# A change to a kernel

A Trainium2 kernel in raw Bass. Each change is traced through the code before it is run; then its result is given, and at the end why.

## The inputs

From the reference program:

~~~python
kernel_name = 'mk_lm_tower_d2_tok_ids256_r4_342f4c'
~~~

The reference program's inputs, by name, type and shape:

~~~text
x: int32 [32, 256]
L0_tok_W: float32 [50257, 64]
L0_attn_ln_g: float32 [64]
L0_attn_ln_b: float32 [64]
L0_attn_Wp: float32 [64, 64]
L0_attn_bp: float32 [64]
L0_attn_Wcf: float32 [64, 64]
L0_attn_bcf: float32 [64]
L0_attn_Wcb: float32 [64, 64]
L0_attn_bcb: float32 [64]
L0_attn_Wdbc_f: float32 [64, 48]
L0_attn_Wdt_f: float32 [16, 64]
L0_attn_bdt_f: float32 [64]
L0_attn_Alog_f: float32 [64, 16]
L0_attn_D_f: float32 [64]
L0_attn_Wdbc_b: float32 [64, 48]
L0_attn_Wdt_b: float32 [16, 64]
L0_attn_bdt_b: float32 [64]
L0_attn_Alog_b: float32 [64, 16]
L0_attn_D_b: float32 [64]
L0_ffn_router_w: float32 [8, 64]
L0_ffn_w1: float32 [8, 64, 64]
L0_ffn_b1: float32 [8, 64]
L0_ffn_w2: float32 [8, 64, 64]
L0_ffn_b2: float32 [8, 64]
L1_attn_ln_gamma: float32 [64]
L1_attn_ln_beta: float32 [64]
L1_attn_W_qkv: float32 [768, 64]
L1_attn_W_gate: float32 [256, 64]
L1_attn_b_gate: float32 [256]
L1_attn_W_final: float32 [64, 256]
L1_attn_b_final: float32 [64]
L1_ffn_weight: float32 [1, 8, 64, 64]
L1_ffn_proj_w: float32 [8, 64]
L1_ffn_proj_b: float32 [8]
L1_ffn_scale: float32 [1, 1, 64]
~~~

## The kernel

This version passes the check below. Parts that the changes do not touch are left out, as marked.

~~~python
from contextlib import ExitStack
import concourse.bass as bass
from concourse import mybir
F32 = mybir.dt.float32
BF16 = mybir.dt.bfloat16
I32 = mybir.dt.int32
U16 = mybir.dt.uint16
ALU = mybir.AluOpType
ACT = mybir.ActivationFunctionType
AX = mybir.AxisListType
P = 128
D = 64
SEQ = 256
BATCH = 32
GROUPS = 8
N = 512
TILES = 8
STATES = 16
DT_RANK = 16
EXPERTS = 8
HEADS = 8
HEAD_DIM = 32
EPS = 1e-5
STATE0, STATE_DT = 44, 2.5
ATT0, ATT_DT = 2, 1.7
ATT1 = ATT0 + ATT_DT * 34
BIN0, BIN_DT = ATT1 + 8, 0.7
PREP0 = 58
TAIL0 = 126
END = BIN0 + 15 + BIN_DT * (D + 2) + 1
SOFTPLUS_CAP = 40.0
RING = 3
RING_S = 4
_WIDTHS = [
# ... lines 35 to 45 left out
NCONST = _at
class Signal:
    def __init__(self, sem, per, seed=0):
        self.sem, self.per, self.seed = sem, per, seed
    def __call__(self, g, k):
        return self.sem, g * self.per + (k + self.seed)
def weave(*stages):
    at = [(next(s), i) for i, s in enumerate(stages)]
    while at:
        slot, i = min(at)
        at.remove((slot, i))
        following = next(stages[i], None)
        if following is not None:
            at.append((max(following, slot), i))
def iterations(fori, scan, experts, attention):
    weave(scan(0))
    weave(scan(1), experts(0))
    with fori(2, GROUPS) as i:
        weave(scan(i), experts(i - 1), attention(i - 2))
    weave(experts(GROUPS - 1), attention(GROUPS - 2))
    weave(attention(GROUPS - 1))
def not_first(g):
    return not isinstance(g, int) or g > 0
def bcast(ap, n):
    p, m = ap.shape
    return ap.unsqueeze(2).to_broadcast([p, m, n])
def build_tower(nc, table, ids, consts, selectors, ones_sel, w_exp, out):
    with ExitStack() as ctx:
        def sb(name, shape, dt=F32):
            return ctx.enter_context(nc.sbuf_tensor(name, shape, dt))
        signals = {}
        def sig(name, per, seed=0):
            s = Signal(ctx.enter_context(nc.semaphore(name)), per, seed)
            signals[name] = s
            return s
        cst = sb("cst", [P, NCONST])
        def C(name, i=0, w=None, rows=P):
            at, width = COL[name]
            w = width if w is None else w
            return cst[0:rows, at + i * w:at + (i + 1) * w]
# ... lines 86 to 89 left out
        idx_all = sb("idx_all", [P, (GROUPS + 1) * TILES], I32)
        idx = sb("idx", [P, TILES], I32)
        negA = sb("negA", [P, 2 * STATES])
        Wdt = sb("Wdt", [P, 2, P])
        half_bg = sb("half_bg", [P, 2])
        half_Wf = sb("half_Wf", [P, 2, D])
        emb = sb("emb", [P, N])
        hM = sb("hM", [P, N])
        hB = sb("hB", [P, N])
        stM = sb("stM", [P, 8, TILES])
        z1 = sb("z1", [P, N])
        um = sb("um", [P, 2, N])
        u = sb("u", [P, 2, N])
        r1 = um[0:96, :, :].rearrange("p j n -> p (j n)")
        SX = sb("SX", [96, 2, 2 * N], BF16)
# ... lines 105 to 108 left out
        hs = sb("hs", [P, 2, N])
        hi, mid = (bx[0:96, j, :].bitcast(BF16) for j in range(2))
        pC = sb("pC", [P, RING, N])
        xnF = pC[:, 0, :]
        xcM, sqM = pC[:, 1, :], pC[:, 2, :]
        xlM, xnM = sqM, xcM
        acc = sb("acc", [P, 2, N])
        th, sy, mF = pC, bx, hs[:, 0, :]
        hR = sb("hR", [P, N])
        xcR, sqR = sb("xcR", [P, N]), sb("sqR", [P, N])
        xR, xnR = sqR, xcR
        stR = sb("stR", [P, 8, TILES])
        aF = sb("aF", [P, N])
        nF = sb("nF", [P, N])
        rt = sb("rt", [P, 7, TILES * EXPERTS])
        rs8 = sb("rs8", [P, 9, TILES])
        comb = sb("comb", [P, TILES * EXPERTS])
        cT = nF[0:16, :]
# ... lines 127 to 138 left out
        nmx = sb("nmx", [P, RING_S, 2])
        rsum = sb("rsum", [P, RING_S, 2])
        rinv = sb("rinv", [P, RING_S, 2])
        prob = sb("prob", [P, RING_S, 2, SEQ])
        vs = sb("vs", [P, RING_S, 2, HEAD_DIM])
        xb = xcS[:, 0:N // 2].bitcast(BF16)
        G = xcS[0:96, N // 2:N].bitcast(BF16)
        sg = prob[:, :, 0, :].bitcast(BF16)
        outT = hS
        banks = [ctx.enter_context(nc.psum_tensor(f"ps{i}", [P, N], F32)) for i in range(8)]
        mb, eb, bb = ([b[:, :] for b in x] for x in (banks[0:2], banks[2:4], banks[4:8]))
        loaded = sig("loaded", 0)
        prepared = sig("prepared", 0)
        emb_landed = sig("emb_landed", 16 * TILES)
        idx_copied = sig("idx_copied", 1)
        emb_used = sig("emb_used", 1)
        chain_m, chain_e, chain_s = sig("chain_m", 3), sig("chain_e", 24), sig("chain_s", 2)
        ln_xc = [sig(f"ln_xc{i}", 1) for i in range(4)]
        ln_sq = [sig(f"ln_sq{i}", 1) for i in range(4)]
        ln_var = [sig(f"ln_var{i}", 1) for i in range(4)]
        ln_rs = [sig(f"ln_rs{i}", 6 if i in (0, 2) else 2) for i in range(4)]
        xl_ready = sig("xl_ready", 1)
        xn_ready = sig("xn_ready", 1)
        hM_ready = sig("hM_ready", 1)
        xnT_ready = sig("xnT_ready", 1)
        xnF_ready = sig("xnF_ready", 1)
        z1p_ready = sig("z1p_ready", 1)
        z1_ready = sig("z1_ready", 1)
        upre_ready = sig("upre_ready", 2)
# ... lines 168 to 192 left out
        h1_ready = sig("h1_ready", 1)
# ... lines 194 to 240 left out
        hR_done = sig("hR_done", 1)
        out_ready = sig("out_ready", 1)
        stored = sig("stored", 16, seed=16)
        LOADS = 5
        PREP_V = 3 + 3 + 8 * 6 + 1
        PREPARED = 1 + 1 + PREP_V
        block = ctx.enter_context(nc.Block())
        @block.sync
        def _(sp):
            sp.dma_start(idx_all[:, :], ids).then_inc(loaded.sem, 16)
            sp.dma_start(cst[:, :], consts).then_inc(loaded.sem, 16)
            sp.dma_start(sel[:, :, :].bitcast(U16), selectors).then_inc(loaded.sem, 16)
            sp.dma_start(ones_w[:, :, :].bitcast(U16), ones_sel).then_inc(loaded.sem, 16)
            sp.dma_start(kz[0:96, 0:8, :], w_exp).then_inc(loaded.sem, 16)
            sp.sem_inc(stored.sem, 16)
            def scan(g):
                yield 0
            def experts(g):
                yield 80
                for i in range(4):
                    sp.wait_ge(*pjA_done(g, 4 + i + 1))
                    if not_first(g):
                        sp.wait_ge(*sc_ready(g - 1, 32))
                    for r in range(4):
                        rows = slice(32 * r, 32 * r + 32)
                        sp.dma_start(kz[rows, 4 * i + r, :], kF[rows, i, :]).then_inc(kz_landed.sem, 16)
            def attention(g):
                yield END + 3
                sp.wait_ge(*out_ready(g, 1))
                start = g * P
                sp.dma_start(out[bass.ds(start, P), :], outT[:, :]).then_inc(stored.sem, 16)
            iterations(sp.Fori, scan, experts, attention)
            sp.wait_ge(*stored(GROUPS, 0))
            sp.wait_ge(*emb_landed(GROUPS + 1, 0))
        @block.gpsimd
        def _(pool):
            def gather(k):
                pool.indirect_dma_start(emb[:, k * D:(k + 1) * D], None, table,
                                        bass.IndirectOffsetOnAxis(ap=idx[:, k:k + 1], axis=0)
                                        ).then_inc(emb_landed.sem, 16)
            def root(g, i, st):
                var, rs, t, v2, r2 = (st[:, j, :] for j in range(1, 6))
                done = ln_rs[i]
                pool.wait_ge(*ln_var[i](g, 1))
                pool.tensor_tensor(t, var, C("eps64"), ALU.add).then_inc(done.sem, 1)
                pool.wait_ge(*done(g, 1))
                pool.tensor_tensor(rs, t, C("mhalf"), ALU.pow).then_inc(done.sem, 1)
                if done.per == 6:
                    pool.wait_ge(*done(g, 2))
                    pool.tensor_tensor(t, rs, rs, ALU.mult).then_inc(done.sem, 1)
                    pool.wait_ge(*done(g, 3))
                    pool.tensor_tensor(v2, t, var, ALU.mult).then_inc(done.sem, 1)
                    pool.wait_ge(*done(g, 4))
                    pool.tensor_tensor(v2, v2, C("eps"), ALU.add).then_inc(done.sem, 1)
                    pool.wait_ge(*done(g, 5))
                    pool.tensor_tensor(r2, v2, C("mhalf"), ALU.pow).then_inc(done.sem, 1)
            def normalise_again(g, i, xn, x, st):
                def tiles(ap):
                    return ap.rearrange("p (k d) -> p k d", k=TILES)
                pool.wait_ge(*ln_rs[i](g, 6))
                return pool.tensor_tensor(tiles(xn), tiles(x), bcast(st[:, 5, :], D), ALU.mult)
            pool.wait_ge(loaded.sem, 16 * LOADS)
            pool.tensor_copy(idx[:, :], idx_all[:, 0:TILES]).then_inc(idx_copied.sem, 1)
            pool.wait_ge(idx_copied.sem, 1)
            for k in range(TILES):
                gather(k)
            def scan(g):
                yield 0
                pool.wait_ge(*emb_landed(g, 16 * TILES))
                pool.wait_ge(*emb_used(g, 1))
                pool.tensor_copy(idx[:, :], idx_all[:, bass.ds(g * TILES + TILES, TILES)]).then_inc(idx_copied.sem, 1)
                yield 4.5
                pool.wait_ge(*idx_copied(g, 2))
                root(g, 0, stM)
                yield 8
                pool.wait_ge(*xl_ready(g, 1))
                normalise_again(g, 0, xnM, xlM, stM).then_inc(xn_ready.sem, 1)
                yield 10
                pool.tensor_tensor(hM[:, :], hM[:, :], xlM, ALU.add).then_inc(hM_ready.sem, 1)
                for k in range(TILES):
                    yield 14 + 3 * k
                    gather(k)
                yield STATE0 + 4
                pool.wait_ge(*delta_ready(g, 2))
                pool.tensor_tensor(du[:, 1, :], delta[:, 1, :], u[:, 1, :], ALU.mult).then_inc(du_b_ready.sem, 1)
                for d in range(2):
                    for n in range(STATES):
                        k = d * STATES + n
                        yield STATE0 + STATE_DT * k + 2.5
                        if n == 0:
                            pool.wait_ge(*acc_init(g, d + 1))
                        pool.wait_ge(*p_done(g, k + 1))
                        if n:
                            pool.wait_ge(*acc_done(g, k))
                        pool.tensor_tensor(acc[:, d, :], acc[:, d, :], pC[:, k % RING, :], ALU.add
                                           ).then_inc(acc_done.sem, 1)
            def experts(g):
                yield 4.5
                root(g, 1, stR)
                yield 10
                pool.wait_ge(*xm_ready(g, 1))
                pool.tensor_tensor(hR[:, :], hR[:, :], xR[:, :], ALU.add).then_inc(hm_ready.sem, 1)
                yield PREP0 + 4
                root(g, 2, stR)
                yield PREP0 + 8
                pool.wait_ge(*xa_ready(g, 1))
                normalise_again(g, 2, xnR[:, :], xR[:, :], stR).then_inc(xaa_ready.sem, 1)
                yield PREP0 + 9
                pool.tensor_tensor(hR[:, :], hR[:, :], xR[:, :], ALU.add).then_inc(hR_done.sem, 1)
            def attention(g):
                yield 0
                pool.wait_ge(*pjV_done(g, 4))
                for w in range(32):
                    sb_, a, r = w // 8, w // 4 % 2, w % 4
                    s, b = divmod(sb_, 2)
                    h = 4 * b + r
                    yield ATT0 + ATT_DT * w + 3.2
                    pool.wait_ge(*exp_done(g, 2 * w + 2))
                    if w >= RING_S:
                        pool.wait_ge(*ot_done(g, w - RING_S + 1))
                    pool.tensor_tensor(rinv[:, w % RING_S, :], rsum[:, w % RING_S, :], C("mone"), ALU.pow
                                       ).then_inc(rinv_ready.sem, 1)
                    pool.wait_ge(*rinv_ready(g, w + 1))
                    v = vT[:, 2 * s + a, :].rearrange("p (c m) -> p c m", c=2)[:, :, h * HEAD_DIM:(h + 1) * HEAD_DIM]
                    pool.tensor_tensor(vs[:, w % RING_S, :, :], v, bcast(rinv[:, w % RING_S, :], HEAD_DIM), ALU.mult
                                       ).then_inc(vs_ready.sem, 1)
                yield BIN0 + 4
                root(g, 3, stS)
            iterations(pool.Fori, scan, experts, attention)
        @block.tensor
        def _(pe):
            def flip(dst, src):
                for k in range(4):
                    i = pe.transpose(dst[:, k * P:(k + 1) * P], src[:, k * P:(k + 1) * P], ident)
                return i
            def mm(dst, lhsT, rhs, start=True, stop=True):
                return pe.matmul(dst, lhsT, rhs, start=start, stop=stop)
            def scan(g):
                yield 13.5
                pe.wait_ge(*xn_ready(g, 1))
                flip(mb[0], xnM).then_inc(xnT_ready.sem, 1)
                yield 16.5
                pe.wait_ge(*xnF_ready(g, 1))
                mm(mb[1], C("Wp"), xnF).then_inc(z1p_ready.sem, 1)
                for d in range(2):
                    yield 19 + d
                    if d == 0:
                        pe.wait_ge(*z1_ready(g, 1))
                    mm(mb[d], C("Wc", d, 128), z1[:, :]).then_inc(upre_ready.sem, 1)
                for d in range(2):
                    yield 27 + 5 * d
                    if d:
                        pe.wait_ge(*r1_ready(g, 1))
                    else:
                        pe.wait_ge(*u_ready(g, 2))
                    for j in range(2):
                        i = mm(mb[j][0:96, :], C("Wx", 2 * d + j, 96), u[:, d, :])
                    i.then_inc(xp_ready.sem, 1)
                for d in range(2):
                    yield 36.5 + d
                    pe.wait_ge(*r1_ready(g, 2))
                    mm(mb[d], Wdt[:, d, :], u[:, d, :]).then_inc(dpre_ready.sem, 1)
                for k in range(2 * STATES):
                    d, n = divmod(k, STATES)
                    yield STATE0 + STATE_DT * k - (1.7 if k else 1)
                    if k == 0:
                        pe.wait_ge(*delta_ready(g, 2))
                    else:
                        pe.wait_ge(*bx_done(g, k))
                    if n == 0:
                        pe.wait_ge(*sx_ready(g, d + 1))
                    mm(mb[0], sel[:, n, :], SX[:, d, 0:N]).then_inc(b_ready.sem, 1)
                    yield STATE0 + STATE_DT * k
                    if k:
                        pe.wait_ge(*p_done(g, k))
                    mm(mb[1], sel[:, n, :], SX[:, d, N:2 * N]).then_inc(c_ready.sem, 1)
                yield TAIL0 + 3
                pe.wait_ge(*m_ready(g, 1))
                flip(mb[0], mF).then_inc(mT_ready.sem, 1)
            def experts(g):
                def hidden(v):
                    if v == 1:
                        pe.wait_ge(*ls_ready(g, 1))
                    if v >= 2:
                        pe.wait_ge(*ge_ready(g, v - 1))
                    mm(eb[v % 2], C("W1", v, 128), aF[:, :]).then_inc(hp_ready.sem, 1)
                def spread(v):
                    ep, s = divmod(v, 2)
# ... lines 429 to 500 left out
            def attention(g):
# ... lines 502 to 543 left out
                pe.wait_ge(*xfF_ready(g, 2))
                mm(bb[1][0:96, :], C("proj"), aS[:, :]).then_inc(gp_ready.sem, 1)
                def expand(w):
                    if w >= 3:
                        pe.wait_ge(*sg_ready(g, w - 2))
                    o = 16 * (w % 4) + w // 4
                    mm(bb[w % 3], Wt[:, o, :], G).then_inc(w_ready.sem, 1)
                def reduce(w):
                    q, j = w % 4, w // 4
# ... lines 553 to 569 left out
            mm(mb[0][:, 0:P], C("dt_in", 0, 128, 32), C("dt_out", 0, 128, 32))
            mm(mb[1][:, 0:P], C("dt_in_b", 0, 128, 32), C("dt_out", 1, 128, 32)).then_inc(prepared.sem, 1)
            pe.wait_ge(prepared.sem, PREPARED)
            iterations(pe.Fori, scan, experts, attention)
        @block.scalar
        def _(act):
            def square(g, i, dst, src):
                act.wait_ge(*ln_xc[i](g, 1))
                act.activation(dst, src, ACT.Square).then_inc(ln_sq[i].sem, 1)
            def softplus_log(g, i):
                act.wait_ge(*um_ready(g, i + 1))
                act.activation(um[:, i % 2, :], um[:, i % 2, :], ACT.Exp).then_inc(se_ready.sem, 1)
                act.wait_ge(*se_ready(g, i + 1))
                act.activation(um[:, i % 2, :], um[:, i % 2, :], ACT.Ln, bias=1.0).then_inc(sl_ready.sem, 1)
            def scan(g):
                yield 0
                act.preload_act_table_set("natural_log_exp_and_others")
                yield 2.5
                square(g, 0, sqM, xcM)
                yield 15
                act.wait_ge(*xnT_ready(g, 1))
                act.activation(xnF, mb[0], ACT.Identity, bias=C("ln_b"), scale=C("ln_g")
                               ).then_inc(xnF_ready.sem, 1)
                yield 18
                act.wait_ge(*z1p_ready(g, 1))
                act.activation(z1[:, :], mb[1], ACT.Identity, bias=C("bp")).then_inc(z1_ready.sem, 1)
                for d in range(2):
                    yield 22.5 + 1.5 * d
                    softplus_log(g, d)
                for d in range(2):
                    yield 28.5 + 5 * d
                    act.wait_ge(*xp_ready(g, d + 1))
                    for j in range(2):
                        i = act.activation(hi[:, j * N:(j + 1) * N], mb[j][0:96, :], ACT.Copy)
                    i.then_inc(hi_ready.sem, 1)
                    yield 31.5 + 5 * d
                    act.wait_ge(*r1_ready(g, d + 1))
                    act.activation(mid, r1, ACT.Copy).then_inc(mid_ready.sem, 1)
                for d in range(2):
                    yield 39 + 1.5 * d
                    softplus_log(g, 2 + d)
                for k in range(2 * STATES):
                    d, n = divmod(k, STATES)
                    yield STATE0 + STATE_DT * k - 2
                    if n == 0:
                        act.wait_ge(*delta_ready(g, d + 1))
                    if n >= RING:
                        act.wait_ge(*h_done(g, k - RING + 1))
                    cols = slice(1, SEQ) if d == 0 else slice(0, SEQ - 1)
                    src = delta[:, d, :].rearrange("p (a t) -> p a t", a=2)[:, :, cols]
                    dst = dA[:, d, n % RING, :].rearrange("p (a t) -> p a t", a=2)[:, :, cols]
                    act.activation(dst, src, ACT.Exp, scale=negA[:, k:k + 1]).then_inc(dA_ready.sem, 1)
                yield TAIL0
                act.wait_ge(*acc_done(g, 2 * STATES))
                for d, src in enumerate((acc[:, 0, :], acc[:, 1, :], z1[:, :])):
                    act.activation(th[:, d, :], src, ACT.Tanh, scale=0.5).then_inc(th_ready.sem, 1)
            def experts(g):
                yield 2.5
                square(g, 1, sqR[:, :], xcR[:, :])
                yield 10.5
                act.wait_ge(*xmT_ready(g, 1))
                act.activation(aF[:, :], eb[0], ACT.Copy).then_inc(xmF_ready.sem, 1)
                def hidden():
                    for v in range(8):
# ... lines 634 to 645 left out
                act.wait_ge(*mo_mm(g, 8))
                act.activation(aF[:, :], eb[1], ACT.Copy).then_inc(moF_ready.sem, 1)
                yield PREP0 + 2
                square(g, 2, sqR[:, :], xcR[:, :])
                yield PREP0 + 9.5
                act.wait_ge(*xaT_ready(g, 1))
                act.activation(aF[:, :], eb[0], ACT.Copy).then_inc(xaF_ready.sem, 1)
                yield PREP0 + 14.5
                act.wait_ge(*xaT_ready(g, 2))
# ... lines 655 to 672 left out
            def attention(g):
                for w in range(32):
                    yield ATT0 + ATT_DT * w + 2
                    act.wait_ge(*nmx_ready(g, w + 1))
                    if w >= RING_S:
                        act.wait_ge(*ot_done(g, w - RING_S + 1))
                    for c in range(2):
                        act.activation(prob[:, w % RING_S, c, :], bb[w % 3][:, c * SEQ:(c + 1) * SEQ], ACT.Exp,
                                       bias=nmx[:, w % RING_S, c:c + 1], accum_out=rsum[:, w % RING_S, c:c + 1]
                                       ).then_inc(exp_done.sem, 1)
                yield ATT1 + 4
                act.wait_ge(*fo_ready(g, 1))
                act.activation(aS[:, :], bb[0], ACT.Identity, bias=C("bf")).then_inc(foF_ready.sem, 1)
                yield BIN0 + 2
                square(g, 3, sqS[:, :], xcS[:, :])
                yield BIN0 + 10.5
                act.wait_ge(*xfT_ready(g, 1))
                act.activation(aS[:, :], bb[0], ACT.Copy).then_inc(xfF_ready.sem, 1)
                act.activation(xb, bb[0], ACT.Sign).then_inc(xfF_ready.sem, 1)
                for w in range(D):
                    yield BIN0 + 15.5 + BIN_DT * w
                    act.wait_ge(*w_ready(g, w + 1))
                    if w >= RING_S:
                        act.wait_ge(*red_done(g, w - RING_S + 1))
                    act.activation(sg[:, w % RING_S, :], bb[w % 3], ACT.Sign).then_inc(sg_ready.sem, 1)
                yield END
                act.wait_ge(*red_done(g, D))
                act.activation(aS[:, :], bb[3], ACT.Identity, bias=0.0, scale=C("scale")).then_inc(yF_ready.sem, 1)
            act.wait_ge(loaded.sem, 16 * LOADS)
            act.activation(negA[:, :], C("Alog"), ACT.Exp).then_inc(prepared.sem, 1)
            act.wait_ge(prepared.sem, PREPARED)
            iterations(act.Fori, scan, experts, attention)
        @block.vector
        def _(dve):
            tt, ts, stt, red = dve.tensor_tensor, dve.tensor_scalar, dve.scalar_tensor_tensor, dve.tensor_reduce
            steps = {}
            def link(chain, g, ins):
                steps[chain] = steps.get(chain, 0) % chain.per + 1
                ins.then_inc(chain.sem, 1)
                dve.wait_ge(*chain(g, steps[chain]))
            def tiles(ap):
                return ap.rearrange("p (k d) -> p k d", k=TILES)
            def centre(chain, g, i, h, xc, st):
                link(chain, g, red(st[:, 0, :], tiles(h), AX.X, ALU.add))
                stt(tiles(xc), bcast(st[:, 0, :], D), -1.0 / D, tiles(h), ALU.mult, ALU.add).then_inc(ln_xc[i].sem, 1)
            def square_sum(g, i, sq, st):
                dve.wait_ge(*ln_sq[i](g, 1))
                red(st[:, 1, :], tiles(sq), AX.X, ALU.add).then_inc(ln_var[i].sem, 1)
            def normalise(g, i, x, xc, st):
                dve.wait_ge(*ln_rs[i](g, 2))
                return stt(tiles(x), tiles(xc), float(D) ** 0.5, bcast(st[:, 2, :], D), ALU.mult, ALU.mult)
            def clip(g, i, x, src, bias):
                ts(x, src, bias, None, ALU.add).then_inc(lin_ready.sem, 1)
                dve.wait_ge(*lin_ready(g, i + 1))
                ts(um[:, i % 2, :], x, SOFTPLUS_CAP, None, ALU.min).then_inc(um_ready.sem, 1)
            def softplus(g, i, x):
                dve.wait_ge(*sl_ready(g, i + 1))
                return tt(x, x, um[:, i % 2, :], ALU.max)
            def scan(g):
                def weigh_b(k):
                    d = k // STATES
                    dve.wait_ge(*b_ready(g, k + 1))
                    dve.wait_ge(*(du_b_ready if d else du_f_ready)(g, 1))
                    tt(bx[:, k % 2, :], du[:, d, :], mb[0], ALU.mult).then_inc(bx_done.sem, 1)
                yield 0
                dve.wait_ge(*emb_landed(g, 16 * TILES))
                if not_first(g):
                    dve.wait_ge(*h1_ready(g - 1, 1))
                tt(hM[:, :], emb[:, :], C("pe"), ALU.add).then_inc(emb_used.sem, 1)
                yield 1
                dve.wait_ge(*emb_used(g, 1))
                centre(chain_m, g, 0, hM[:, :], xcM, stM)
                yield 4
                square_sum(g, 0, sqM, stM)
                yield 7
                normalise(g, 0, xlM, xcM, stM).then_inc(xl_ready.sem, 1)
                for d in range(2):
                    yield 21 + 1.5 * d
                    dve.wait_ge(*upre_ready(g, d + 1))
                    clip(g, d, u[:, d, :], mb[d], C("bc", d, 1))
                for d in range(2):
                    yield 24.5 + 1.5 * d
                    softplus(g, d, u[:, d, :]).then_inc(u_ready.sem, 1)
                dve.wait_ge(*u_ready(g, 2))
                for d in range(2):
                    yield 30 + 5 * d
                    dve.wait_ge(*hi_ready(g, d + 1))
                    if d:
                        dve.wait_ge(*sx_ready(g, 1))
                    for j in range(2):
                        i = stt(r1[:, j * N:(j + 1) * N], hi[:, j * N:(j + 1) * N], C("n1", rows=96),
                                mb[j][0:96, :], ALU.mult, ALU.add)
                    i.then_inc(r1_ready.sem, 1)
                    yield 33 + 5 * d
                    dve.wait_ge(*r1_ready(g, d + 1))
                    dve.wait_ge(*mid_ready(g, d + 1))
                    stt(SX[:, d, :], mid, C("n2", rows=96), r1, ALU.mult, ALU.add).then_inc(sx_ready.sem, 1)
                for d in range(2):
                    yield 38 + d
                    if d == 0:
                        dve.wait_ge(*sx_ready(g, 2))
                    dve.wait_ge(*dpre_ready(g, d + 1))
                    clip(g, 2 + d, delta[:, d, :], mb[d], C("bdt", d, 1))
                yield 40.5
                for d in range(2):
                    ts(acc[:, d, :], u[:, d, :], C("Dskip", d, 1), None, ALU.mult).then_inc(acc_init.sem, 1)
                for d in range(2):
                    yield 41.5 + d
                    softplus(g, 2 + d, delta[:, d, :]).then_inc(delta_ready.sem, 1)
                dve.wait_ge(*delta_ready(g, 1))
                tt(du[:, 0, :], delta[:, 0, :], u[:, 0, :], ALU.mult).then_inc(du_f_ready.sem, 1)
                yield STATE0
                weigh_b(0)
                for k in range(2 * STATES):
# ... lines 787 to 795 left out
                    yield STATE0 + STATE_DT * k + 1.8
                    dve.wait_ge(*c_ready(g, k + 1))
                    dve.wait_ge(*h_done(g, k + 1))
                    if k == 2:
                        dve.wait_ge(*hM_ready(g, 1))
                    if k >= RING:
                        dve.wait_ge(*acc_done(g, k - RING + 1))
                    tt(pC[:, k % RING, :], hs[:, k % 2, :], mb[1], ALU.mult).then_inc(p_done.sem, 1)
                yield TAIL0 + 2
                dve.wait_ge(*acc_done(g, 2 * STATES))
                dve.wait_ge(*th_ready(g, 3))
                dve.wait_ge(*z1_ready(g, 1))
                stt(sy[:, 0, :], th[:, 0, :], 1.0, acc[:, 0, :], ALU.add, ALU.mult)
                link(chain_m, g, stt(sy[:, 1, :], th[:, 1, :], 1.0, acc[:, 1, :], ALU.add, ALU.mult))
                stt(th[:, 2, :], th[:, 2, :], 1.0, z1[:, :], ALU.add, ALU.mult)
                link(chain_m, g, tt(sy[:, 0, :], sy[:, 0, :], sy[:, 1, :], ALU.add))
                stt(mF, sy[:, 0, :], 0.25, th[:, 2, :], ALU.mult, ALU.mult).then_inc(m_ready.sem, 1)
                yield TAIL0 + 5
                dve.wait_ge(*mT_ready(g, 1))
                dve.wait_ge(*hM_ready(g, 1))
                tt(hB[:, :], hM[:, :], mb[0], ALU.add).then_inc(h1_ready.sem, 1)
            def experts(g):
                e8 = EXPERTS
                def t3(j):
                    return rt[:, j, :].rearrange("p (k e) -> p k e", e=e8)
                yield 0.2
                dve.wait_ge(*h1_ready(g, 1))
                if not_first(g):
                    dve.wait_ge(*hS_ready(g - 1, 1))
                link(chain_e, g, dve.tensor_copy(hR[:, :], hB[:, :]))
                yield 1
                centre(chain_e, g, 1, hR[:, :], xcR[:, :], stR)
                yield 4
                square_sum(g, 1, sqR[:, :], stR)
                yield 7.5
                normalise(g, 1, xR[:, :], xcR[:, :], stR).then_inc(xm_ready.sem, 1)
                mx, sm, ri, m1, i1, m2, i2, dn, rd = (rs8[:, j, :] for j in range(9))
                logits = eb[1][:, 0:TILES * e8].rearrange("p (k e) -> p k e", e=e8)
# ... lines 834 to 836 left out
                link(chain_e, g, red(mx, logits, AX.X, ALU.max))
                tt(t3(0), logits, bcast(mx, e8), ALU.subtract).then_inc(ls_ready.sem, 1)
                yield 16
                dve.wait_ge(*le_ready(g, 1))
# ... lines 841 to 887 left out
            def attention(g):
                def row_max(w):
                    dve.wait_ge(*sc_ready(g, w + 1))
                    red(nmx[:, w % RING_S, :], bb[w % 3].rearrange("p (c t) -> p c t", c=2), AX.X, ALU.max,
                        negate=True).then_inc(nmx_ready.sem, 1)
                yield 0
                dve.wait_ge(*hR_done(g, 1))
                if not_first(g):
                    dve.wait_ge(*stored(g, 0))
                dve.tensor_copy(hS[:, :], hR[:, :]).then_inc(hS_ready.sem, 1)
                for w in range(33):
                    if w < 32:
                        yield ATT0 + ATT_DT * w + 1.2
                        row_max(w)
                    if w >= 8 and w % 8 == 0:
                        i = w // 8 - 1
                        yield ATT0 + ATT_DT * (w - 1) + 4
                        dve.wait_ge(*ot_done(g, 8 * i + 8))
                        dve.wait_ge(*pjA_done(g, 8 + i + 1))
                        stt(og[:, i, :], thg[:, i, :], 1.0, bb[3], ALU.add, ALU.mult).then_inc(og_ready.sem, 1)
                yield BIN0
                dve.wait_ge(*foT_ready(g, 1))
                link(chain_s, g, tt(hS[:, :], hS[:, :], bb[1], ALU.add))
                centre(chain_s, g, 3, hS[:, :], xcS[:, :], stS)
                yield BIN0 + 3.5
                square_sum(g, 3, sqS[:, :], stS)
                yield BIN0 + 7.5
                normalise(g, 3, xS[:, :], xcS[:, :], stS).then_inc(xf_ready.sem, 1)
                yield BIN0 + 13.5
                dve.wait_ge(*gp_ready(g, 1))
                ts(G, bb[1][0:96, :], C("pb", rows=96), 0.0, ALU.add, ALU.is_gt).then_inc(G_ready.sem, 1)
                for w in range(D):
                    yield BIN0 + 16 + BIN_DT * w
                    if w == 0:
                        dve.wait_ge(*xfF_ready(g, 2))
                    dve.wait_ge(*sg_ready(g, w + 1))
                    tt(sg[:, w % RING_S, :], sg[:, w % RING_S, :], xb, ALU.mult).then_inc(zz_ready.sem, 1)
                yield END + 2
                dve.wait_ge(*yT_ready(g, 1))
                tt(outT[:, :], hS[:, :], bb[0], ALU.add).then_inc(out_ready.sem, 1)
            dve.wait_ge(loaded.sem, 16 * LOADS)
            dve.memset(dA[:, :, :, :], 0.0).then_inc(prepared.sem, 1)
            ts(half_bg[:, :], C("bg"), 0.5, None, ALU.mult).then_inc(prepared.sem, 1)
            ts(half_Wf[:, :, :].rearrange("p b d -> p (b d)"), C("Wf"), 0.5, None, ALU.mult).then_inc(prepared.sem, 1)
            dve.wait_ge(prepared.sem, 3 + 1 + 1)
            ts(negA[:, :], negA[:, :], -1.0, None, ALU.mult).then_inc(prepared.sem, 1)
            for d in range(2):
                dve.tensor_copy(Wdt[:, d, :], mb[d][:, 0:P]).then_inc(prepared.sem, 1)
            n = 3 + 1 + 1 + 3
            for q in range(8):
# ... lines 938 to 947 left out
                for s in range(2):
                    ts(Wt[:, 8 * q:8 * q + 8, s * D:(s + 1) * D], w.rearrange("p (o i) -> p o i", i=D),
                       C("w_s", s, 1, 96), None, ALU.mult).then_inc(prepared.sem, 1)
                n += 2
            dve.wait_ge(prepared.sem, n)
            dve.memset(kz[:, :, :], 0.0).then_inc(prepared.sem, 1)
            assert n + 1 == PREPARED, n
            iterations(dve.Fori, scan, experts, attention)
            assert all(steps[c] == c.per for c in steps), {k: v for k, v in zip("mes", steps.values())}
def layout(inputs):
    import numpy as np
    f = np.float32
    c = np.zeros((P, NCONST), f)
    def at(name, i=0, w=None):
        a, width = COL[name]
        w = width if w is None else w
        return c[:, a + i * w:a + (i + 1) * w]
# ... lines 965 to 1025 left out
    at("iota")[:] = np.tile(np.arange(EXPERTS, dtype=f), TILES)
# ... lines 1027 to 1051 left out
def kernel(**inputs):
# ... lines 1053 to 1057 left out
    args = [nc.dram_tensor(k, a.shape, mybir.dt.from_np(a.dtype), kind="ExternalInput").ap()
            for k, a in arrays.items()]
    args.append(nc.dram_tensor("out", (GROUPS * P, N), F32, kind="ExternalOutput").ap())
# ... lines 1061 to 1065 left out
~~~

## The check

Each version is built for the chip and then run in the instruction-level simulator with its race detector on. The run must end, and the outputs must be finite and agree with the reference within bounds. A version can fail by a data race, a semaphore race, a deadlock, NaN or inf, wrong values, a read of memory that it has not written, or a refusal by the build. The simulator fills memory that was never written with NaN and refuses most reads of bytes that still belong to an earlier tile. The race detector takes semaphore waits and drains, with what follows from them, as order. Queue order serves between TensorE's matmuls and transposes, except in the row-tile case below; on another engine it does not order a compute instruction's write after an earlier compute instruction's read, whatever the distance. It also counts as data races, when nothing orders them, two engines on one PSUM bank and 32-partition quadrant, reads included; two matmuls from different row tiles of one tiling mode into one bank and quadrant; and two Pool instructions in which different Q7 cores both read or both write the same 16 partitions, the cores being counted from each operand's start partition. A wait on an engine's compute instruction covers its earlier compute instructions. Most reads of SBUF or PSUM bytes last written under another tensor's name are refused, padding included.

## Change 1, to the kernel above

~~~diff
--- before.py
+++ after.py
@@ -1,4 +1,5 @@
 from contextlib import ExitStack
+from itertools import chain
 import concourse.bass as bass
 from concourse import mybir
 F32 = mybir.dt.float32
@@ -21,12 +22,13 @@
 HEADS = 8
 HEAD_DIM = 32
 EPS = 1e-5
-STATE0, STATE_DT = 44, 2.5
+STATE0, STATE_DT = 26, 2.5
 ATT0, ATT_DT = 2, 1.7
 ATT1 = ATT0 + ATT_DT * 34
 BIN0, BIN_DT = ATT1 + 8, 0.7
 PREP0 = 58
-TAIL0 = 126
+EMB0 = 98
+TAIL0 = 108
 END = BIN0 + 15 + BIN_DT * (D + 2) + 1
 SOFTPLUS_CAP = 40.0
 RING = 3
@@ -57,11 +59,12 @@
         following = next(stages[i], None)
         if following is not None:
             at.append((max(following, slot), i))
-def iterations(fori, scan, experts, attention):
-    weave(scan(0))
-    weave(scan(1), experts(0))
+def iterations(fori, embed, scan, experts, attention):
+    weave(embed(0))
+    weave(scan(0), embed(1))
+    weave(scan(1), chain(experts(0), embed(2)))
     with fori(2, GROUPS) as i:
-        weave(scan(i), experts(i - 1), attention(i - 2))
+        weave(scan(i), chain(experts(i - 1), embed(i + 1)), attention(i - 2))
     weave(experts(GROUPS - 1), attention(GROUPS - 2))
     weave(attention(GROUPS - 1))
 def not_first(g):
@@ -93,10 +96,10 @@
         Wdt = sb("Wdt", [P, 2, P])
         half_bg = sb("half_bg", [P, 2])
         half_Wf = sb("half_Wf", [P, 2, D])
-        emb = sb("emb", [P, N])
+        hN = sb("hN", [P, N])
+        z1N = sb("z1N", [P, N])
+        stM = sb("stM", [P, 8, TILES])
         hM = sb("hM", [P, N])
-        hB = sb("hB", [P, N])
-        stM = sb("stM", [P, 8, TILES])
         z1 = sb("z1", [P, N])
         um = sb("um", [P, 2, N])
         u = sb("u", [P, 2, N])
@@ -109,9 +112,6 @@
         hs = sb("hs", [P, 2, N])
         hi, mid = (bx[0:96, j, :].bitcast(BF16) for j in range(2))
         pC = sb("pC", [P, RING, N])
-        xnF = pC[:, 0, :]
-        xcM, sqM = pC[:, 1, :], pC[:, 2, :]
-        xlM, xnM = sqM, xcM
         acc = sb("acc", [P, 2, N])
         th, sy, mF = pC, bx, hs[:, 0, :]
         hR = sb("hR", [P, N])
@@ -120,6 +120,7 @@
         stR = sb("stR", [P, 8, TILES])
         aF = sb("aF", [P, N])
         nF = sb("nF", [P, N])
+        xcM, sqM, xlM, xnM, xnF = xcR[:, :], sqR[:, :], sqR[:, :], xcR[:, :], aF[:, :]
         rt = sb("rt", [P, 7, TILES * EXPERTS])
         rs8 = sb("rs8", [P, 9, TILES])
         comb = sb("comb", [P, TILES * EXPERTS])
@@ -139,6 +140,7 @@
         nmx = sb("nmx", [P, RING_S, 2])
         rsum = sb("rsum", [P, RING_S, 2])
         rinv = sb("rinv", [P, RING_S, 2])
+        spare = sb("spare", [P, TILES])
         prob = sb("prob", [P, RING_S, 2, SEQ])
         vs = sb("vs", [P, RING_S, 2, HEAD_DIM])
         xb = xcS[:, 0:N // 2].bitcast(BF16)
@@ -151,15 +153,20 @@
         prepared = sig("prepared", 0)
         emb_landed = sig("emb_landed", 16 * TILES)
         idx_copied = sig("idx_copied", 1)
-        emb_used = sig("emb_used", 1)
-        chain_m, chain_e, chain_s = sig("chain_m", 3), sig("chain_e", 24), sig("chain_s", 2)
+        pe_added = sig("pe_added", 1)
+        h_moved = sig("h_moved", 1)
+        z1_moved = sig("z1_moved", 1)
+        h1_moved = sig("h1_moved", 1)
+        chain_0, chain_m = sig("chain_0", 1), sig("chain_m", 2)
+        chain_e, chain_s = sig("chain_e", 23), sig("chain_s", 2)
         ln_xc = [sig(f"ln_xc{i}", 1) for i in range(4)]
         ln_sq = [sig(f"ln_sq{i}", 1) for i in range(4)]
         ln_var = [sig(f"ln_var{i}", 1) for i in range(4)]
         ln_rs = [sig(f"ln_rs{i}", 6 if i in (0, 2) else 2) for i in range(4)]
         xl_ready = sig("xl_ready", 1)
         xn_ready = sig("xn_ready", 1)
-        hM_ready = sig("hM_ready", 1)
+        hN_ready = sig("hN_ready", 1)
+        spare_done = sig("spare_done", 1)
         xnT_ready = sig("xnT_ready", 1)
         xnF_ready = sig("xnF_ready", 1)
         z1p_ready = sig("z1p_ready", 1)
@@ -253,6 +260,8 @@
             sp.dma_start(ones_w[:, :, :].bitcast(U16), ones_sel).then_inc(loaded.sem, 16)
             sp.dma_start(kz[0:96, 0:8, :], w_exp).then_inc(loaded.sem, 16)
             sp.sem_inc(stored.sem, 16)
+            def embed(g):
+                yield 0
             def scan(g):
                 yield 0
             def experts(g):
@@ -269,13 +278,13 @@
                 sp.wait_ge(*out_ready(g, 1))
                 start = g * P
                 sp.dma_start(out[bass.ds(start, P), :], outT[:, :]).then_inc(stored.sem, 16)
-            iterations(sp.Fori, scan, experts, attention)
+            iterations(sp.Fori, embed, scan, experts, attention)
             sp.wait_ge(*stored(GROUPS, 0))
             sp.wait_ge(*emb_landed(GROUPS + 1, 0))
         @block.gpsimd
         def _(pool):
             def gather(k):
-                pool.indirect_dma_start(emb[:, k * D:(k + 1) * D], None, table,
+                pool.indirect_dma_start(hN[:, k * D:(k + 1) * D], None, table,
                                         bass.IndirectOffsetOnAxis(ap=idx[:, k:k + 1], axis=0)
                                         ).then_inc(emb_landed.sem, 16)
             def root(g, i, st):
@@ -304,21 +313,23 @@
             pool.wait_ge(idx_copied.sem, 1)
             for k in range(TILES):
                 gather(k)
-            def scan(g):
-                yield 0
-                pool.wait_ge(*emb_landed(g, 16 * TILES))
-                pool.wait_ge(*emb_used(g, 1))
-                pool.tensor_copy(idx[:, :], idx_all[:, bass.ds(g * TILES + TILES, TILES)]).then_inc(idx_copied.sem, 1)
-                yield 4.5
-                pool.wait_ge(*idx_copied(g, 2))
+            def embed(g):
+                yield EMB0 + 4.5
                 root(g, 0, stM)
-                yield 8
+                yield EMB0 + 8
                 pool.wait_ge(*xl_ready(g, 1))
                 normalise_again(g, 0, xnM, xlM, stM).then_inc(xn_ready.sem, 1)
-                yield 10
-                pool.tensor_tensor(hM[:, :], hM[:, :], xlM, ALU.add).then_inc(hM_ready.sem, 1)
+                yield EMB0 + 10
+                pool.tensor_tensor(hN[:, :], hN[:, :], xlM, ALU.add).then_inc(hN_ready.sem, 1)
+            def scan(g):
+                yield 0.5
+                pool.wait_ge(*emb_landed(g, 16 * TILES))
+                pool.tensor_copy(idx[:, :], idx_all[:, bass.ds(g * TILES + TILES, TILES)]).then_inc(idx_copied.sem, 1)
+                pool.wait_ge(*idx_copied(g, 2))
+                pool.wait_ge(*h_moved(g, 1))
+                pool.tensor_tensor(spare[:, :], C("eps"), C("eps"), ALU.mult).then_inc(spare_done.sem, 1)
                 for k in range(TILES):
-                    yield 14 + 3 * k
+                    yield 3 + 4 * k
                     gather(k)
                 yield STATE0 + 4
                 pool.wait_ge(*delta_ready(g, 2))
@@ -366,7 +377,7 @@
                                        ).then_inc(vs_ready.sem, 1)
                 yield BIN0 + 4
                 root(g, 3, stS)
-            iterations(pool.Fori, scan, experts, attention)
+            iterations(pool.Fori, embed, scan, experts, attention)
         @block.tensor
         def _(pe):
             def flip(dst, src):
@@ -375,20 +386,23 @@
                 return i
             def mm(dst, lhsT, rhs, start=True, stop=True):
                 return pe.matmul(dst, lhsT, rhs, start=start, stop=stop)
+            def embed(g):
+                yield EMB0 + 13.5
+                pe.wait_ge(*xn_ready(g, 1))
+                flip(eb[0], xnM).then_inc(xnT_ready.sem, 1)
+                yield EMB0 + 16.5
+                pe.wait_ge(*xnF_ready(g, 1))
+                mm(eb[1], C("Wp"), xnF).then_inc(z1p_ready.sem, 1)
             def scan(g):
-                yield 13.5
-                pe.wait_ge(*xn_ready(g, 1))
-                flip(mb[0], xnM).then_inc(xnT_ready.sem, 1)
-                yield 16.5
-                pe.wait_ge(*xnF_ready(g, 1))
-                mm(mb[1], C("Wp"), xnF).then_inc(z1p_ready.sem, 1)
-                for d in range(2):
-                    yield 19 + d
+                for d in range(2):
+                    yield 1 + d
                     if d == 0:
                         pe.wait_ge(*z1_ready(g, 1))
-                    mm(mb[d], C("Wc", d, 128), z1[:, :]).then_inc(upre_ready.sem, 1)
-                for d in range(2):
-                    yield 27 + 5 * d
+                        if not_first(g):
+                            pe.wait_ge(*h1_ready(g - 1, 1))
+                    mm(mb[d], C("Wc", d, 128), z1N[:, :]).then_inc(upre_ready.sem, 1)
+                for d in range(2):
+                    yield 9 + 5 * d
                     if d:
                         pe.wait_ge(*r1_ready(g, 1))
                     else:
@@ -397,7 +411,7 @@
                         i = mm(mb[j][0:96, :], C("Wx", 2 * d + j, 96), u[:, d, :])
                     i.then_inc(xp_ready.sem, 1)
                 for d in range(2):
-                    yield 36.5 + d
+                    yield 18.5 + d
                     pe.wait_ge(*r1_ready(g, 2))
                     mm(mb[d], Wdt[:, d, :], u[:, d, :]).then_inc(dpre_ready.sem, 1)
                 for k in range(2 * STATES):
@@ -570,7 +584,7 @@
             mm(mb[0][:, 0:P], C("dt_in", 0, 128, 32), C("dt_out", 0, 128, 32))
             mm(mb[1][:, 0:P], C("dt_in_b", 0, 128, 32), C("dt_out", 1, 128, 32)).then_inc(prepared.sem, 1)
             pe.wait_ge(prepared.sem, PREPARED)
-            iterations(pe.Fori, scan, experts, attention)
+            iterations(pe.Fori, embed, scan, experts, attention)
         @block.scalar
         def _(act):
             def square(g, i, dst, src):
@@ -581,32 +595,37 @@
                 act.activation(um[:, i % 2, :], um[:, i % 2, :], ACT.Exp).then_inc(se_ready.sem, 1)
                 act.wait_ge(*se_ready(g, i + 1))
                 act.activation(um[:, i % 2, :], um[:, i % 2, :], ACT.Ln, bias=1.0).then_inc(sl_ready.sem, 1)
+            def embed(g):
+                yield EMB0 + 2.5
+                if not isinstance(g, int) or g > 1:
+                    act.wait_ge(*hR_done(g - 2, 1))
+                square(g, 0, sqM, xcM)
+                yield EMB0 + 15
+                act.wait_ge(*xnT_ready(g, 1))
+                act.activation(xnF, eb[0], ACT.Identity, bias=C("ln_b"), scale=C("ln_g")
+                               ).then_inc(xnF_ready.sem, 1)
+                yield EMB0 + 18
+                act.wait_ge(*z1p_ready(g, 1))
+                if not_first(g):
+                    act.wait_ge(*z1_moved(g - 1, 1))
+                act.activation(z1N[:, :], eb[1], ACT.Identity, bias=C("bp")).then_inc(z1_ready.sem, 1)
             def scan(g):
                 yield 0
                 act.preload_act_table_set("natural_log_exp_and_others")
-                yield 2.5
-                square(g, 0, sqM, xcM)
-                yield 15
-                act.wait_ge(*xnT_ready(g, 1))
-                act.activation(xnF, mb[0], ACT.Identity, bias=C("ln_b"), scale=C("ln_g")
-                               ).then_inc(xnF_ready.sem, 1)
-                yield 18
-                act.wait_ge(*z1p_ready(g, 1))
-                act.activation(z1[:, :], mb[1], ACT.Identity, bias=C("bp")).then_inc(z1_ready.sem, 1)
-                for d in range(2):
-                    yield 22.5 + 1.5 * d
+                for d in range(2):
+                    yield 4.5 + 1.5 * d
                     softplus_log(g, d)
                 for d in range(2):
-                    yield 28.5 + 5 * d
+                    yield 10.5 + 5 * d
                     act.wait_ge(*xp_ready(g, d + 1))
                     for j in range(2):
                         i = act.activation(hi[:, j * N:(j + 1) * N], mb[j][0:96, :], ACT.Copy)
                     i.then_inc(hi_ready.sem, 1)
-                    yield 31.5 + 5 * d
+                    yield 13.5 + 5 * d
                     act.wait_ge(*r1_ready(g, d + 1))
                     act.activation(mid, r1, ACT.Copy).then_inc(mid_ready.sem, 1)
                 for d in range(2):
-                    yield 39 + 1.5 * d
+                    yield 21 + 1.5 * d
                     softplus_log(g, 2 + d)
                 for k in range(2 * STATES):
                     d, n = divmod(k, STATES)
@@ -625,6 +644,7 @@
                     act.activation(th[:, d, :], src, ACT.Tanh, scale=0.5).then_inc(th_ready.sem, 1)
             def experts(g):
                 yield 2.5
+                act.wait_ge(*hN_ready(g + 1, 1))
                 square(g, 1, sqR[:, :], xcR[:, :])
                 yield 10.5
                 act.wait_ge(*xmT_ready(g, 1))
@@ -701,7 +721,7 @@
             act.wait_ge(loaded.sem, 16 * LOADS)
             act.activation(negA[:, :], C("Alog"), ACT.Exp).then_inc(prepared.sem, 1)
             act.wait_ge(prepared.sem, PREPARED)
-            iterations(act.Fori, scan, experts, attention)
+            iterations(act.Fori, embed, scan, experts, attention)
         @block.vector
         def _(dve):
             tt, ts, stt, red = dve.tensor_tensor, dve.tensor_scalar, dve.scalar_tensor_tensor, dve.tensor_reduce
@@ -728,34 +748,40 @@
             def softplus(g, i, x):
                 dve.wait_ge(*sl_ready(g, i + 1))
                 return tt(x, x, um[:, i % 2, :], ALU.max)
+            def embed(g):
+                yield EMB0
+                dve.wait_ge(*emb_landed(g, 16 * TILES))
+                tt(hN[:, :], hN[:, :], C("pe"), ALU.add).then_inc(pe_added.sem, 1)
+                yield EMB0 + 1
+                dve.wait_ge(*pe_added(g, 1))
+                centre(chain_0, g, 0, hN[:, :], xcM, stM)
+                yield EMB0 + 4
+                square_sum(g, 0, sqM, stM)
+                yield EMB0 + 7
+                normalise(g, 0, xlM, xcM, stM).then_inc(xl_ready.sem, 1)
             def scan(g):
                 def weigh_b(k):
                     d = k // STATES
                     dve.wait_ge(*b_ready(g, k + 1))
                     dve.wait_ge(*(du_b_ready if d else du_f_ready)(g, 1))
                     tt(bx[:, k % 2, :], du[:, d, :], mb[0], ALU.mult).then_inc(bx_done.sem, 1)
-                yield 0
-                dve.wait_ge(*emb_landed(g, 16 * TILES))
+                yield 0.5
+                dve.wait_ge(*hN_ready(g, 1))
                 if not_first(g):
-                    dve.wait_ge(*h1_ready(g - 1, 1))
-                tt(hM[:, :], emb[:, :], C("pe"), ALU.add).then_inc(emb_used.sem, 1)
-                yield 1
-                dve.wait_ge(*emb_used(g, 1))
-                centre(chain_m, g, 0, hM[:, :], xcM, stM)
-                yield 4
-                square_sum(g, 0, sqM, stM)
-                yield 7
-                normalise(g, 0, xlM, xcM, stM).then_inc(xl_ready.sem, 1)
-                for d in range(2):
-                    yield 21 + 1.5 * d
+                    dve.wait_ge(*h1_moved(g - 1, 1))
+                dve.tensor_copy(hM[:, :], hN[:, :]).then_inc(h_moved.sem, 1)
+                dve.wait_ge(*z1_ready(g, 1))
+                dve.tensor_copy(z1[:, :], z1N[:, :]).then_inc(z1_moved.sem, 1)
+                for d in range(2):
+                    yield 3 + 1.5 * d
                     dve.wait_ge(*upre_ready(g, d + 1))
                     clip(g, d, u[:, d, :], mb[d], C("bc", d, 1))
                 for d in range(2):
-                    yield 24.5 + 1.5 * d
+                    yield 6.5 + 1.5 * d
                     softplus(g, d, u[:, d, :]).then_inc(u_ready.sem, 1)
                 dve.wait_ge(*u_ready(g, 2))
                 for d in range(2):
-                    yield 30 + 5 * d
+                    yield 12 + 5 * d
                     dve.wait_ge(*hi_ready(g, d + 1))
                     if d:
                         dve.wait_ge(*sx_ready(g, 1))
@@ -763,21 +789,21 @@
                         i = stt(r1[:, j * N:(j + 1) * N], hi[:, j * N:(j + 1) * N], C("n1", rows=96),
                                 mb[j][0:96, :], ALU.mult, ALU.add)
                     i.then_inc(r1_ready.sem, 1)
-                    yield 33 + 5 * d
+                    yield 15 + 5 * d
                     dve.wait_ge(*r1_ready(g, d + 1))
                     dve.wait_ge(*mid_ready(g, d + 1))
                     stt(SX[:, d, :], mid, C("n2", rows=96), r1, ALU.mult, ALU.add).then_inc(sx_ready.sem, 1)
                 for d in range(2):
-                    yield 38 + d
+                    yield 20 + d
                     if d == 0:
                         dve.wait_ge(*sx_ready(g, 2))
                     dve.wait_ge(*dpre_ready(g, d + 1))
                     clip(g, 2 + d, delta[:, d, :], mb[d], C("bdt", d, 1))
-                yield 40.5
+                yield 22.5
                 for d in range(2):
                     ts(acc[:, d, :], u[:, d, :], C("Dskip", d, 1), None, ALU.mult).then_inc(acc_init.sem, 1)
                 for d in range(2):
-                    yield 41.5 + d
+                    yield 23.5 + d
                     softplus(g, 2 + d, delta[:, d, :]).then_inc(delta_ready.sem, 1)
                 dve.wait_ge(*delta_ready(g, 1))
                 tt(du[:, 0, :], delta[:, 0, :], u[:, 0, :], ALU.mult).then_inc(du_f_ready.sem, 1)
@@ -796,15 +822,13 @@
                     yield STATE0 + STATE_DT * k + 1.8
                     dve.wait_ge(*c_ready(g, k + 1))
                     dve.wait_ge(*h_done(g, k + 1))
-                    if k == 2:
-                        dve.wait_ge(*hM_ready(g, 1))
                     if k >= RING:
                         dve.wait_ge(*acc_done(g, k - RING + 1))
                     tt(pC[:, k % RING, :], hs[:, k % 2, :], mb[1], ALU.mult).then_inc(p_done.sem, 1)
                 yield TAIL0 + 2
                 dve.wait_ge(*acc_done(g, 2 * STATES))
                 dve.wait_ge(*th_ready(g, 3))
-                dve.wait_ge(*z1_ready(g, 1))
+                dve.wait_ge(*z1_moved(g, 1))
                 stt(sy[:, 0, :], th[:, 0, :], 1.0, acc[:, 0, :], ALU.add, ALU.mult)
                 link(chain_m, g, stt(sy[:, 1, :], th[:, 1, :], 1.0, acc[:, 1, :], ALU.add, ALU.mult))
                 stt(th[:, 2, :], th[:, 2, :], 1.0, z1[:, :], ALU.add, ALU.mult)
@@ -812,8 +836,8 @@
                 stt(mF, sy[:, 0, :], 0.25, th[:, 2, :], ALU.mult, ALU.mult).then_inc(m_ready.sem, 1)
                 yield TAIL0 + 5
                 dve.wait_ge(*mT_ready(g, 1))
-                dve.wait_ge(*hM_ready(g, 1))
-                tt(hB[:, :], hM[:, :], mb[0], ALU.add).then_inc(h1_ready.sem, 1)
+                dve.wait_ge(*h_moved(g, 1))
+                tt(hM[:, :], hM[:, :], mb[0], ALU.add).then_inc(h1_ready.sem, 1)
             def experts(g):
                 e8 = EXPERTS
                 def t3(j):
@@ -822,8 +846,9 @@
                 dve.wait_ge(*h1_ready(g, 1))
                 if not_first(g):
                     dve.wait_ge(*hS_ready(g - 1, 1))
-                link(chain_e, g, dve.tensor_copy(hR[:, :], hB[:, :]))
+                dve.tensor_copy(hR[:, :], hM[:, :]).then_inc(h1_moved.sem, 1)
                 yield 1
+                dve.wait_ge(*h1_moved(g, 1))
                 centre(chain_e, g, 1, hR[:, :], xcR[:, :], stR)
                 yield 4
                 square_sum(g, 1, sqR[:, :], stR)
@@ -952,7 +977,7 @@
             dve.wait_ge(prepared.sem, n)
             dve.memset(kz[:, :, :], 0.0).then_inc(prepared.sem, 1)
             assert n + 1 == PREPARED, n
-            iterations(dve.Fori, scan, experts, attention)
+            iterations(dve.Fori, embed, scan, experts, attention)
             assert all(steps[c] == c.per for c in steps), {k: v for k, v in zip("mes", steps.values())}
 def layout(inputs):
     import numpy as np
~~~

### Trace

1. The diff, in order.
- Import `chain`. `STATE0` 44→26, `TAIL0` 126→108, new `EMB0` 98.
- `iterations`: a fifth stage, `embed(g)`, runs one group ahead, chained behind `experts`.
- SBUF: `emb`, `hB` out; `hN`, `z1N`, `spare` in. `xcM, sqM, xlM, xnM, xnF` move from `pC` to `xcR`, `sqR`, `aF`.
- Semaphores: `pe_added`, `h_moved`, `z1_moved`, `h1_moved`, `chain_0`, `hN_ready`, `spare_done` in; `emb_used`, `hM_ready` out; `chain_m` 3→2, `chain_e` 24→23.
- Pool: gathers into `hN`; layer-norm root and adds in `embed`; `spare` write in `scan`.
- PE: `embed` uses `eb[0]`, `eb[1]`; scan reads `z1N` and waits `h1_ready(g - 1)`.
- ACT: `embed` writes `sqR`, `aF`, `z1N`; `experts` waits `hN_ready(g + 1)`.
- DVE: `embed`; copies `hN`→`hM`, `z1N`→`z1`; `hM` updated in place.

2. Counts. `chain_0` has one link per embed: 1%1+1 = 1, matching per 1. `chain_m` lost the centre link and keeps the two `sy` links: 2. `chain_e` lost only the `hR` copy link: 23. The final assert on `steps` holds if the old one held. Inside `link`, the parameter `chain` shadows the import harmlessly, and `iterations` uses the module's name.

3. Group range. `embed(0)`, `embed(1)`, `embed(2)`, then the loop i = 2..7 gives 3..8. Gathers: 8 in the prologue plus 8 per scan, 72 in all, 1152 increments, equal to `emb_landed(9, 0)`. `embed(8)` waits (8+1)·128 = 1152, supplied by scan(7). `experts(7)` waits `hN_ready(8, 1)` = 9, supplied by the nine embeds. These close.

4. `idx`. The prologue copy makes 1, and scan(0) waits `idx_copied(0, 2)` = 2 after its own copy. The rewrite follows `emb_landed(g, 128)`, so all gathers reading the old `idx` have landed. Group g+1's gathers come after that wait, so no later increments can fill it.

5. `hN`. Could a gather for g+1 overwrite live data? Pool first does `pool.wait_ge(*h_moved(g, 1))`. The DVE copy that raises it waits `hN_ready(g, 1)`, and the DVE reads in `centre` are earlier on DVE, hence covered. In `embed`, Pool's in-place add follows `xl_ready`, which covers those reads. The `pe` add waits the full landing. Closed.

6. `hM` in DVE order. The weave of iteration i runs attention at 0, experts at 0.2, scan at 0.5. So `hR` is copied from `hM` and raises `h1_moved(i-1)` before scan waits for it. With scan at slot 0 the order would have been reversed, but it is 0.5. The tail reads `hM` after `h_moved(g, 1)`. `centre` of experts waits `h1_moved(g, 1)` for `hR`. The overwrite of `hR` is guarded by `hS_ready(g - 1, 1)`.

7. `z1N`, `z1`. ACT overwrites `z1N` in embed(g) after `z1_moved(g - 1)`, which covers DVE's copy. Do PE's reads of it finish? ACT in scan(g-1) waited `xp_ready`, whose matmuls follow the two `upre` matmuls on PE. Closed. DVE overwrites `z1` after the previous tail waited `th_ready(g, 3)` (ACT's Tanh reads) and `mT_ready`, which depends on its own `m_ready`. ACT's Tanh reads `z1` after `acc_done(g, 32)`, which follows Pool's waits on `p_done`, later on DVE than the copy.

8. Start of experts(i-1) against embed(i) on shared buffers. `xcR`: DVE's centre is at slot 1, after scan's 0.5 has waited `z1_ready(i, 1)`; that follows PE's flip of `xnM`. `sqR`: Pool's hN add may still read `xlM`, and ACT's square waits exactly `hN_ready(g + 1, 1)`. `aF`: its PE reader ended before `z1p_ready`, which ACT awaited. `eb[0]`: PE waited `xnF_ready`. `eb[1]`: ACT's read ended by `z1_ready`, which PE awaited at slot 1, ahead of the experts work. No bank is touched by two engines here.

9. End of experts(g-2) against embed(g). ACT's write of `sqR` waits `hR_done(g - 2, 1)`, covering Pool's reads of `xR`; for embed(2) the `g > 1` test holds, and embed(0), embed(1) have no experts before them. PE's flip into `eb[0]` waits `xn_ready`, which descends from DVE and, through `ln_sq`, from ACT after their experts parts, so all evacuations of `eb` are behind it. ACT's `aF` write waits `xnT_ready`, after all PE readers. The first DVE write to `xcR` needs PE's flip of `xnR` done. The DVE waits of experts at that point are in left-out lines, so this is neither confirmed nor refuted.

10. embed(1) after embed(0): DVE in scan(0) waited `hN_ready(0)` and `z1_ready(0)`, and slot 98 comes later. Closed for `sqR`, `xcR`; `stM` likewise.

11. `mb[0]`: the last reader of scan(g-1) is the tail `tt(hM...)`, and PE waits `h1_ready(g - 1, 1)` before the first `upre` matmul. `mb[1]`'s reader is earlier on DVE. For g = 0, `prepared` covers the setup copies.

12. Deadlock. The scan slots all move by 18, so producers keep preceding consumers. DVE centre 99, ACT square 100.5, DVE sum 102, Pool root 102.5, DVE normalise 105, Pool 106, PE 111.5, ACT 113, PE 114.5, ACT 116. Pool's last acc add is at 106 against p at 105.3. Tail: ACT 108, DVE 110, PE 111, DVE 113. Each wait looks at a smaller slot. `h_moved` needs `hS_ready(i-2)`, whose `hR_done` and `stored` come from earlier iterations. Pool's attention wait on `pjV_done` now precedes its scan part; its producer is left out, though a wait at slot 0 implies earlier work. A chained stage could be raised past its slots by late experts slots; those printed are at most 80.

13. `pC` without the layer norm. `th` is read by DVE in the tail; its next write at k = 0 comes after `mT_ready`, so the write after read is ordered. The k == 2 wait for `hM_ready` protected `xlM` in `pC[:, 2, :]`, which is no longer there.

14. `spare`: [P, 8], the width already used for `C("eps")` with `v2`. Both inputs are SBUF on Pool, legal by the Trainium skill's PSUM page, which bars only PSUM operands. It is never read, and its rewrites are separated by Pool's waits on later results of its own, such as `acc_done`. SBUF grows by 32 bytes net; semaphores by five. The preload affects table choice only; Square and Identity are cheap functions, and the Trainium skill's ScalarE page says each set holds such fillers.

15. Weighing. The riskiest new access is ACT's square into `sqR` while Pool may still read `xlM` or `xR`; `hN_ready(g + 1, 1)` and `hR_done(g - 2, 1)` close its two directions. What stays open is hidden: DVE's first write to `xcR` and the experts slots near 98. No printed line shows a fault, so a pass is expected.

Verdict before the run: it passes the check (chance of passing: 77 in 100).

### Result

The version passed the check.

## Why change 1 passed

A near version failed with a data race:

~~~text
PsumBankConflict: PSUM bank conflict (core 0): PE WRITE(ps0) and the earlier DVE READ(ps0) both use PSUM bank 0, partitions 0-31, and nothing orders them: the earlier instruction is DVE instruction #190 and engine PE is only synchronized with DVE instructions through #189.
Prior Instruction I-6492 : DVE TensorTensor wait:S[h_moved]>=1 out=[dt.float32@hM_set:[[512, 128], [1, 512]]] in=[dt.float32@hM_set:[[512, 128], [1, 512]], dt.float32@ps0_set:[[512, 128], [1, 512]]] op=AluOpType.add  update:S[h1_ready]++1
[cut]
~~~

From that version to this one:

~~~diff
--- before.py
+++ after.py
@@ -399,4 +399,6 @@
                     if d == 0:
                         pe.wait_ge(*z1_ready(g, 1))
+                        if not_first(g):
+                            pe.wait_ge(*h1_ready(g - 1, 1))
                     mm(mb[d], C("Wc", d, 128), z1N[:, :]).then_inc(upre_ready.sem, 1)
                 for d in range(2):
@@ -643,4 +645,5 @@
             def experts(g):
                 yield 2.5
+                act.wait_ge(*hN_ready(g + 1, 1))
                 square(g, 1, sqR[:, :], xcR[:, :])
                 yield 10.5
~~~

The easiest place to break was PSUM bank 0 between two groups. In the tail of a scan DVE runs `tt(hM[:, :], hM[:, :], mb[0], ALU.add)`, and `mb[0]` is `banks[0]`, that is `ps0`. PE's first write to that bank in the next scan is `mm(mb[d], C("Wc", d, 128), z1N[:, :])`.

In the kernel before the change, PE's first write was `flip(mb[0], xnM)` behind `xn_ready(g, 1)`. That signal descended from DVE work issued after the tail add, so PE was ordered after the read. The change moves that flip to `eb[0]` and computes `z1N` a group early, so `z1_ready(g, 1)` can be met before the tail add of scan(g - 1) has run.

The line that keeps order is `pe.wait_ge(*h1_ready(g - 1, 1))`, met by the increment of the tail add itself. The near version lacks it, and its message names this pair: a PE write of `ps0` against DVE instruction #190, I-6492, which updates `h1_ready`, with PE synchronized only through #189.

The deciding rule is in the check and in the Trainium skill's PSUM page: two engines may not meet unordered in one bank and quadrant, and on the chip a collision raises an error and can return wrong data. What the removal of `act.wait_ge(*hN_ready(g + 1, 1))` alone does was not run; the message does not name it.

The trace in hindsight. The forecast was right. Step 11 decided it: it named the tail reader of `mb[0]` and the wait on `h1_ready(g - 1, 1)`. Step 15 ranked the `sqR` accesses as riskiest, while the failure that was run concerned step 11's pair. Step 8 covered the other added wait, on `hN_ready(g + 1, 1)`.

Step 12 is false in "Each wait looks at a smaller slot": experts at 2.5 waits for `hN_ready(g + 1, 1)`, raised at `EMB0 + 10` = 108, though in the preceding weave. Its "The scan slots all move by 18" is false too: Pool's gathers go from `14 + 3 * k` to `3 + 4 * k`, and the first slots of Pool and DVE go from 0 to 0.5. Step 1 miscounts in "a fifth stage": `iterations` had three stages, so `embed` is the fourth. Step 8's "No bank is touched by two engines here" holds only for unordered accesses, since PE writes `eb[0]` and `eb[1]` and ACT reads them.

Steps 9 and 12 left doubts resting on left-out lines, about the first DVE write to `xcR` and the slots of experts near 98; the pass settles both for the simulator.

To carry over. When a stage is moved a group ahead and its first write leaves a PSUM bank, check what now orders the next writer of that bank after the last reader of the previous group, since the moved stage's signal may have carried that order.
